# A change to a kernel

A Trainium2 kernel in raw Bass. Each change is traced through the code before it is run; then its result is given, and at the end why.

## The inputs

From the reference program:

~~~python
kernel_name = 'mk_cond_seq_d2_seqx_r8_be7c54'
~~~

The reference program's inputs, by name, type and shape:

~~~text
x: float32 [4, 256, 128]
cond_1024: float32 [4, 128]
L0_cond_norm1_w: float32 [128]
L0_cond_film1_w: float32 [128, 256]
L0_cond_film1_b: float32 [256]
L0_cond_q_w: float32 [128, 128]
L0_cond_q_b: float32 [128]
L0_cond_k_w: float32 [128, 128]
L0_cond_k_b: float32 [128]
L0_cond_v_w: float32 [128, 128]
L0_cond_v_b: float32 [128]
L0_cond_proj_w: float32 [128, 128]
L0_cond_proj_b: float32 [128]
L0_cond_norm2_w: float32 [128]
L0_cond_film2_w: float32 [128, 256]
L0_cond_film2_b: float32 [256]
L0_cond_mlp_w1: float32 [128, 512]
L0_cond_mlp_b1: float32 [512]
L0_cond_mlp_w2: float32 [512, 128]
L0_cond_mlp_b2: float32 [128]
L1_cond_W_ada: float32 [128, 128]
L1_cond_b_ada: float32 [128]
L1_cond_ln1_g: float32 [128]
L1_cond_ln1_b: float32 [128]
L1_cond_Wqkv: float32 [3072, 128]
L1_cond_qn_g: float32 [64]
L1_cond_qn_b: float32 [64]
L1_cond_kn_g: float32 [64]
L1_cond_kn_b: float32 [64]
L1_cond_Wout: float32 [128, 1024]
L1_cond_mlp_g: float32 [128]
L1_cond_mlp_b: float32 [128]
L1_cond_Wgate: float32 [8, 128]
L1_cond_fc1s: float32 [8, 512, 128]
L1_cond_b1s: float32 [8, 512]
L1_cond_fc2s: float32 [8, 128, 512]
L1_cond_b2s: float32 [8, 128]
~~~

## The kernel

This version passes the check below. Parts that the changes do not touch are left out, as marked.

~~~python
import concourse.bass as bass
from concourse import mybir
from contextlib import ExitStack
B, N, D = 4, 256, 128
TOK = B * N
P = 128
NT = TOK // P
TB = N // P
FF = 4 * D
FC = FF // P
H, HD = 16, 64
NP = H // 2
UP = 2 * B
E, DD = 8, 512
EC = DD // P
CAP = TOK // E
GR = P // E
VD = HD + 1
EPS0, EPS1 = 1e-6, 1e-5
SCALE0 = float(D) ** -0.5
COLS = {}
for _name, _n in (("norm1_w", 1), ("film1_b", 2), ("q_b", 1), ("k_b", 1), ("v_b", 1), ("norm2_w", 1),
                  ("film2_b", 2), ("mlp_b1", FC), ("b_ada", 1), ("ln1_g", 1), ("ln1_b", 1), ("qn_g", 1),
                  ("qn_b", 1), ("kn_g", 1), ("kn_b", 1), ("mlp_g", 1), ("mlp_b", 1), ("b1s", E * EC)):
    COLS[_name] = sum(n for _, n in COLS.values()), _n
NCOL = sum(n for _, n in COLS.values())
SHIFTS = [28] + list(range(24, -1, -4))
# ... lines 28 to 33 stand in the diff
WOUT_PARTS = {3: [(0, 0), (0, 1)], 9: [(1, 5), (1, 6)], **{s: [(1, s - 4), (0, s - 2)] for s in range(4, 9)}}
HALVES = ((0, 0), (0, 1), (1, 0))
def in_range(p, dp):
# ... lines 37 to 48 stand in the diff
    for p in range(NP - 2, NP):
        for s in range(2, 2 + UP):
            slot_(p, s)
def conditioned_sequence_kernel(nc, x, cols, cond, film1_w, film2_w, wqkvp0, w_ada, mlp_w1, mlp_w2, rows,
                                wqkv, wout, wgate, fc1, fc2, b2s, const32, consti, constm, out):
    f32, bf16, f16, i32 = mybir.dt.float32, mybir.dt.bfloat16, mybir.dt.float16, mybir.dt.int32
    ALU, ACT, AX = mybir.AluOpType, mybir.ActivationFunctionType, mybir.AxisListType
    ds = bass.ds
    ctx = ExitStack()
    with ctx:
# ... lines 59 to 62 left out
        PS = ctx.enter_context(nc.psum_tensor("banks", [P, 8, 512], f32))
        cols_sb = sb("cols_sb", [P, NCOL])
        cond_sb = sb("cond_sb", [P, B])
        film_w = [sb("film1_sb", [P, 2 * D]), sb("film2_sb", [P, 2 * D])]
        w0 = sb("w0", [P, 4, D])
        wada_sb = sb("wada_sb", [P, D])
# ... lines 69 to 71 left out
        wout_sb = sb("wout_sb", [P, NP, D])
        wgate_sb = sb("wgate_sb", [P, E])
        fc1_sb = sb("fc1_sb", [P, E, DD])
        wqkv_sb = fc1_sb[:, :, :].rearrange("p e c -> p (e c)")[:, 0:NP * 3 * P].rearrange(
            "p (a g c) -> p a g c", a=NP, g=3)
        wqkv16 = sb("wqkv16", [P, 2, NP, 3 * P], f16)
# ... lines 78 to 85 left out
        ident = c32[:, 0:P]
        mhalf = sb("mhalf", [P, 2 * 4])
        def col(name, i=0):
            o = COLS[name][0] + i
            return cols_sb[:, o:o + 1]
        x0 = y_out = sb("x0_out", [P, NT, D])
        x2 = sb("x2", [P, NT, D])
        x3 = sb("x3", [P, NT, D])
        xn = [sb(f"xn{i}", [P, NT, D]) for i in range(2)]
        hT0 = sb("hT0", [P, TOK])
        hT = [hT0, hT0, hT0]
        h16 = sb("h16", [P, 2, TOK], f16)
# ... lines 98 to 101 left out
        stats = sb("stats", [P, 2, NT, 6])
        mv = sb("mv", [P, 2, NT, 2])
        silu = sb("silu", [P, 4, B])
        film1c = sb("film1c", [P, 2])
        fA = [sb("fA0", [P, B]), sb("fA1", [P, B])]
        fB = [sb(f"fB{i}", [P, B]) for i in range(3)]
        qbs = sb("qbs", [P, 1])
# ... lines 109 to 125 left out
        v0, xpb, x1, x1b, oT0 = (rows_of(part(i)) if i < 4 else part(i) for i in range(5))
# ... lines 127 to 131 left out
        wsum = sb("wsum", [P, NP, 4])
        wmean = sb("wmean", [P, NP, 4])
        qg8 = sb("qg8", [P, 2])
        qk_raw = sb("qk_raw", [P, NT, 2 * P])
        qk_sq = sb("qk_sq", [P, TB, 2 * P])
        qk_ss = sb("qk_ss", [P, 8])
        qk_var = sb("qk_var", [P, 8])
        qk_rs = sb("qk_rs", [P, 8])
        qT = sb("qT", [P, B, N])
        kT = sb("kT", [P, B, N])
        vv = sb("vv", [P, 2, NT, 2, VD], f16)
# ... lines 143 to 175 left out
        film_in, l0_in, mlp_in, qkvw_in, out_in, fc_in, const_in = (
            sem(n) for n in ("film_in", "l0_in", "mlp_in", "qkvw_in", "out_in", "fc_in", "const_in"))
        film_mm, silu_exp, silu_rdy, film_rdy = (sem(n) for n in ("film_mm", "silu_exp", "silu_rdy", "film_rdy"))
        ada_mm = sem("ada_mm")
        mhalf_rdy, xpb_rdy, x1b_rdy, ones_rdy, wsum_rdy, wc_rdy, w16_rdy, h16_rdy = (
            sem(n) for n in ("mhalf_rdy", "xpb_rdy", "x1b_rdy", "ones_rdy", "wsum_rdy", "wc_rdy", "w16_rdy",
                             "h16_rdy"))
        ph_rdy, v_copied = sem("ph_rdy"), sem("v_copied")
        ss_rdy, rs_rdy, xn_rdy, t_done, h_rdy = ([sem(f"{n}{i}") for i in range(4)] for n in
                                                 ("ss_rdy", "rs_rdy", "xn_rdy", "t_done", "h_rdy"))
        qkv0_mm, qk0_rdy, v0_rdy, s0_mm, nm0_rdy, exp0_rdy, pn0_rdy, pt0_mm, pt0_rdy, o0_mm, o0_rdy, proj_mm, \
            x1_rdy, up_mm, gel_rdy, down_mm, x2_rdy = (sem(n) for n in (
# ... lines 188 to 190 left out
        qkv_mm, qkv_copied, sq_rdy, qkss_rdy, var_rdy, rs1_rdy, qkn_rdy, qkt_mm, qk_rdy = (
            sem(n) for n in ("qkv_mm", "qkv_copied", "sq_rdy", "qkss_rdy", "var_rdy", "rs1_rdy", "qkn_rdy",
# ... lines 193 to 210 left out
        w_all = wqkv_sb.rearrange("p a g c -> p (a g c)")
        w_half = [wqkv16[:, i, :, :].rearrange("p a c -> p (a c)") for i in range(2)]
        block = ctx.enter_context(nc.Block())
        @block.sync
        def _(sp):
            xv = x.rearrange("(t p) d -> p t d", p=P)
            for b in range(B):
                sp.dma_start(tiles(x0, b), tiles(xv, b)).then_inc(x_in[b], 16)
            sp.dma_start(w0[:, :, :], wqkvp0).then_inc(l0_in, 16)
            sp.dma_start(rows_sb[:, :, :], rows).then_inc(l0_in, 16)
            sp.dma_start(w1_sb[:, :], mlp_w1).then_inc(mlp_in, 16)
            sp.dma_start(w2_sb[:, :, :], mlp_w2).then_inc(mlp_in, 16)
            sp.dma_start(wqkv_sb[:, :, :, :], wqkv).then_inc(qkvw_in, 16)
# ... lines 224 to 229 left out
            sp.wait_ge(w16_rdy, 2)
# ... lines 231 to 237 left out
        def _(pool):
            steps = [0]
            def rstd(dst, tmp, src, scale, eps, done):
                n = src.shape[1]
                nc.gpsimd.tensor_scalar(tmp, src, scale, eps, ALU.mult, ALU.add).then_inc(pool_step, 1)
                steps[0] += 1
                pool.wait_ge(pool_step, steps[0])
                nc.gpsimd.tensor_tensor(dst, tmp, mhalf[:, 0:n], ALU.pow).then_inc(done, 1)
            nc.gpsimd.memset(mhalf[:, :], -0.5).then_inc(mhalf_rdy, 1)
            nc.gpsimd.memset(vv[:, 0, :, :, HD:VD], 1.0).then_inc(ones_rdy, 1)
# ... lines 248 to 294 stand in the diff
            nc.gpsimd.tensor_copy(xh[:, 0, :, :], xn[1][:, :, :]).then_inc(xh_rdy, 1)
            pool.wait_ge(xh_rdy, 1)
            nc.gpsimd.tensor_tensor(xh[:, 1, :, :], xn[1][:, :, :], xh[:, 0, :, :],
                                    ALU.subtract).then_inc(xh_rdy, 1)
        def wout_product(pe, mm, i, a):
            for t in range(4 * i, 4 * i + 4):
                pe.wait_ge(ot_rdy, 4 * a + t // TB + 1)
                last = mm(PS[:, 4 + i, (t % 4) * P:(t % 4 + 1) * P], oT[:, a, t * P:(t + 1) * P],
                          wout_sb[:, a, :], start=(a == 0 and t % 4 == 0), stop=(a == NP - 1),
                          skip_group_check=True)
            return last
        def experts_pe(pe, mm, tr):
            for i in range(2):
                wout_product(pe, mm, i, NP - 1).then_inc(wo_mm, 1)
            for i in range(2):
                pe.wait_ge(x3_rdy, i + 1)
                for t in range(4):
                    last = tr(PS[:, 2 + i, t * P:(t + 1) * P], x3[:, 4 * i + t, :], ident)
                last.then_inc(x3t_mm, 1)
            for i in range(2):
                pe.wait_ge(x3t_rdy, i + 1)
                for t in range(4 * i, 4 * i + 4):
                    last = mm(PS[:, 0, t * E:(t + 1) * E], x3T[:, t * P:(t + 1) * P], wgate_sb[:, :],
# ... lines 318 to 320 left out
            for t in range(NT):
                last = tr(PS[:, 5 + t // 4, (t % 4) * P:(t % 4 + 1) * P],
                          gx[:, t, :, :].rearrange("p e j -> p (e j)"), ident)
# ... lines 324 to 326 left out
            tr(PS[:, 7, 0:P], gx2[:, :, :, :].rearrange("p e t j -> p (e t j)"), ident).then_inc(gt_mm, 1)
            with pe.Fori(0, NR) as r:
                pe.wait_ge(ok_rdy, r + 1)
                mm(PS[:, 4, 0:1], blockb[:, :], okb[:, :], start=True, stop=True).then_inc(k_mm, 1)
            pe.wait_ge(tie_rdy, 1)
            mm(PS[:, 5, 0:1], cm[:, 1, :], cnt[:, 1:2], start=True, stop=False)
            mm(PS[:, 5, 0:1], cm[:, 2, :], cnt[:, 2:3], start=False, stop=True).then_inc(tie_mm, 1)
            pe.wait_ge(off_rdy, 1)
            mm(PS[:, 6, 0:1], cm[:, 2, :], cnt[:, 3:4], start=True, stop=True).then_inc(off_mm, 1)
            pe.wait_ge(slot_rdy, 1)
            tr(PS[:, 7, 0:P], slot[:, :], ident).then_inc(slot_mm, 1)
# ... lines 338 to 359 left out
            for e in range(E + 2):
# ... lines 361 to 367 left out
                if 1 <= e <= E:
# ... lines 369 to 374 left out
                    for c in range(EC):
                        last = mm(PS[:, 4 + f % 2, 0:D], hid[:, f % 2, c, :], fc2_sb[:, f, c, :],
                                  start=(c == 0), stop=(c == EC - 1))
                    last.then_inc(fc2_mm, 1)
                if e >= 2:
                    f = e - 2
                    pe.wait_ge(y_rdy, f + 1)
                    for t in range(NT):
                        for j in range(2):
                            last = mm(PS[:, 6 + t // 4, (t % 4) * D:(t % 4 + 1) * D],
# ... lines 385 to 392 left out
        def _(pe):
            mm, tr = nc.tensor.matmul, nc.tensor.transpose
            pe.wait_ge(film_in, 64)
            for i in range(2):
                for j in range(2):
                    o = 4 * (2 * i + j)
                    last = mm(PS[:, 7, o:o + B], film_w[i][:, j * D:(j + 1) * D], cond_sb[:, :],
# ... lines 400 to 417 stand in the diff
                h = hT[0][:, b * N:(b + 1) * N]
                mm(PS[:, 4 + b, 0:N], w0[:, 0, :], h, start=True, stop=True)
                mm(PS[:, 4 + b, N:2 * N], w0[:, 1, :], h, start=True, stop=True)
                for t in range(TB):
# ... lines 422 to 434 stand in the diff
                    for t in range(TB):
# ... lines 436 to 463 stand in the diff
                        last = mm(PS[:, b, t * P:(t + 1) * P],
# ... lines 465 to 473 stand in the diff
                wait(pe, exp_rdy, u - 1)
                hs = slice(hh * HD, (hh + 1) * HD)
                for t in range(TB):
                    last = mm(PS[:, s % 2, t * N:(t + 1) * N], qT[hs, b, t * P:(t + 1) * P], kT[hs, b, :],
                              start=True, stop=True)
                last.then_inc(s_mm, 1)
            def one(p):
# ... lines 481 to 497 stand in the diff
                u = UP * p + s
                pe.wait_ge(exp_rdy, u + 1)
                wait(pe, pt_rdy, u - 1)
                for m in range(TB):
                    for t in range(TB):
                        last = tr(PS[:, 2 + s % 2, m * N + t * P:m * N + (t + 1) * P],
                                  pr[:, s % 2, t, m * P:(m + 1) * P], ident)
                last.then_inc(pt_mm, 1)
            def turn_qk(p, b):
                g = 4 * p + b
                pe.wait_ge(qkn_rdy, g + 1)
                wait(pe, qk_rdy, g)
                for i in range(2):
                    for t in range(TB):
                        last = tr(PS[:, 5, i * N + t * P:i * N + (t + 1) * P], qk_raw[:, b * TB + t, i * P:(i + 1) * P],
                                  ident)
                last.then_inc(qkt_mm, 1)
            def values(p, s):
                u, b, hh = UP * p + s, (s % UP) // 2, s % 2
                pe.wait_ge(pt_rdy, u + 1)
                wait(pe, o_rdy, u)
                for t in range(TB):
                    for m in range(TB):
                        for n, (i, j) in enumerate(HALVES):
                            last = mm(PS[:, 6, t * VD:(t + 1) * VD], pT[:, s % 2, i, m, t * P:(t + 1) * P],
                                      vv[:, j, b * TB + m, hh, :], start=(m == 0 and n == 0),
                                      stop=(m == TB - 1 and n == 2))
                last.then_inc(pv_mm, 1)
            def turn_out(p, b):
                g = 4 * p + b
                pe.wait_ge(o_rdy, 2 * g + 2)
                if isinstance(p, int):
                    wait(pe, ot_rdy, g)
# ... lines 531 to 542 stand in the diff
                        turn_qk(p + dp, b)
                if s in (3, 5, 7, 9) and in_range(p, 0):
                    turn_out(p, (s - 3) // 2)
                if has_unit(p, s - 1):
                    values(p, s - 1)
                if in_range(p, 1):
                    make_qkv(p + 1, s - 2)
                elif s > 2:
                    pe.wait_ge(out_in, 64)
                    pe.wait_ge(v_copied, NT * NP)
                    if s > 3:
# ... lines 554 to 560 stand in the diff
            av = nc.scalar.activation
            act.dma_start(cols_sb[:, :], cols).then_inc(film_in, 16)
            act.dma_start(cond_sb[:, :], cond).then_inc(film_in, 16)
            act.dma_start(film_w[0][:, :], film1_w).then_inc(film_in, 16)
            act.dma_start(film_w[1][:, :], film2_w).then_inc(film_in, 16)
            act.dma_start(c32[:, :], const32).then_inc(const_in, 16)
# ... lines 567 to 615 stand in the diff
                act.wait_ge(nm_rdy, u + 1)
                wait(act, pt_mm, u - 1)
                for t in range(TB):
                    last = av(pr[:, s % 2, t, :], PS[:, s % 2, t * N:(t + 1) * N], ACT.Exp,
                              bias=nm[:, s % 2, t:t + 1])
                last.then_inc(exp_rdy, 1)
            def norm_qk(p, b):
                g = 4 * p + b
                act.wait_ge(qkt_mm, g + 1)
                av(qT[:, b, :], PS[:, 5, 0:N], ACT.Identity, scale=qg8[:, 0:1], bias=qg8[:, 1:2])
                av(kT[:, b, :], PS[:, 5, N:2 * N], ACT.Identity, scale=col("kn_g"),
                   bias=col("kn_b")).then_inc(qk_rdy, 1)
            def copy_out(p, b):
                g = 4 * p + b
                act.wait_ge(ot_mm, g + 1)
                pp = slice(p, p + 1) if isinstance(p, int) else ds(p, 1)
                av(oT[:, pp, b * N:(b + 1) * N], PS[:, 7, 0:N], ACT.Copy).then_inc(ot_rdy, 1)
            def copy_high(p, s):
                u = UP * p + s
                act.wait_ge(pt_mm, u + 1)
                wait(act, pv_mm, u - 1)
                av(pT[:, s % 2, 0, :, :], PS[:, 2 + s % 2, :].rearrange("p (m n) -> p m n", n=N),
                   ACT.Copy).then_inc(ph_rdy, 1)
            def slot_(p, s):
                if has_unit(p, s):
                    copy_high(p, s)
                if has_unit(p, s + 1):
                    exps(p, s + 1)
                if in_range(p, 1):
                    copy_qkv(p + 1, s - 2)
                for s0, dp, b in TURN_SLOTS:
                    if s == s0 and in_range(p, dp):
# ... lines 648 to 656 stand in the diff
            act.wait_ge(lsub_rdy, 1)
            av(lexp[:, :, :], lsub[:, :, :], ACT.Exp).then_inc(lexp_rdy, 1)
            for i in range(2):
                act.wait_ge(gt_mm, i + 1)
                av(V[:, 512 * i:512 * (i + 1)], PS[:, 5 + i, :], ACT.Copy).then_inc(v_rdy, 1)
            act.wait_ge(nmr_rdy, 1)
            for t in range(NT):
                last = av(xn[1][:, t, :], x3[:, t, :], ACT.Identity, scale=rs[3][:, t:t + 1], bias=nmr[:, t:t + 1])
            last.then_inc(xn3_rdy, 1)
            def copy_slots(t):
                act.wait_ge(oht_mm, t + 1)
                av(ohT[:, :, t * P:(t + 1) * P], PS[:, 2 + t % 4, :].bitcast(bf16).rearrange(
                    "p (e n) -> p e n", e=E), ACT.Copy).then_inc(oht_rdy, 1)
            for t in range(NT - 1):
                copy_slots(t)
            for i in range(2):
                act.wait_ge(gath_mm, i + 1)
                av(gT[:, 4 * i:4 * i + 4, :], PS[:, i, :].rearrange("p (e c) -> p e c", c=CAP), ACT.Identity,
                   scale=col("mlp_g"), bias=col("mlp_b")).then_inc(g_rdy, 1)
            copy_slots(NT - 1)
            for e in range(E):
# ... lines 678 to 680 left out
                for c in range(EC):
                    last = av(hid[:, e % 2, c, :], PS[:, e % 2, c * CAP:(c + 1) * CAP], ACT.Gelu_apprx_tanh,
                              bias=col("b1s", e * EC + c))
                last.then_inc(hid_rdy, 1)
        @block.vector
        def _(dve):
            ts, tt, stt = nc.vector.tensor_scalar, nc.vector.tensor_tensor, nc.vector.scalar_tensor_tensor
            red, cp = nc.vector.tensor_reduce, nc.vector.tensor_copy
            steps = [0]
            def link(ins):
# ... lines 691 to 696 stand in the diff
                    if n >= 2 or i:
                        dve.wait_ge(dve_step, steps[0])
                    last = nc.vector.tensor_tensor_reduce(out=sq[:, t, :], in0=src[:, n, :], in1=src[:, n, :],
                                                          scale=1.0, scalar=0.0, op0=ALU.mult, op1=ALU.add,
                                                          accum_out=ss[i][:, n:n + 1])
                last.then_inc(ss_rdy[i], 1)
            def scaled(i, src, dst, b):
                dve.wait_ge(rs_rdy[i], b + 1)
                for t in range(TB):
# ... lines 706 to 754 stand in the diff
                   ALU.add).then_inc(x1_rdy, 1)
                dve.wait_ge(x1_rdy, b + 1)
                if b:
                    dve.wait_ge(ss_rdy[1], b)
# ... lines 759 to 774 stand in the diff
                   ALU.add).then_inc(x2_rdy, 1)
                dve.wait_ge(x2_rdy, b + 1)
# ... lines 777 to 783 stand in the diff
                    n = b * TB + t
# ... lines 785 to 791 stand in the diff
                dve.wait_ge(h16_rdy, 2 * b + 1)
                tt(h16[:, 1, b * N:(b + 1) * N], h, h16[:, 0, b * N:(b + 1) * N], ALU.subtract).then_inc(h16_rdy, 1)
            def row_max(p, s):
                u = UP * p + s
                dve.wait_ge(s_mm, u + 1)
                wait(dve, exp_rdy, u - 1)
                red(nm[:, s % 2, :], PS[:, s % 2, :].rearrange("p (t m) -> p t m", m=N), AX.X, ALU.max,
                    negate=True).then_inc(nm_rdy, 1)
            def copy_low(p, s):
                u = UP * p + s
                dve.wait_ge(ph_rdy, u + 1)
                tt(pT[:, s % 2, 1, :, :], PS[:, 2 + s % 2, :].rearrange("p (m n) -> p m n", n=N),
                   pT[:, s % 2, 0, :, :], ALU.subtract).then_inc(pt_rdy, 1)
# ... lines 805 to 814 stand in the diff
                dve.wait_ge(qkss_rdy, g + 1)
                wait(dve, rs1_rdy, g)
                ts(qk_var[:, :], qk_ss[:, :], 1.0 / HD, EPS1, ALU.mult, ALU.add).then_inc(var_rdy, 1)
            def normalize(p, s):
                u, b, hh = UP * p + s, (s % UP) // 2, s % 2
                dve.wait_ge(pv_mm, u + 1)
                o = PS[:, 6, 0:TB * VD].rearrange("p (t c) -> p t c", c=VD)
                nc.vector.reciprocal(rec[:, s % 2, :], o[:, :, HD]).then_inc(rec_rdy, 1)
                dve.wait_ge(rec_rdy, u + 1)
                tt(on[:, b * TB:(b + 1) * TB, hh * HD:(hh + 1) * HD], o[:, :, 0:HD],
                   rec[:, s % 2, :].unsqueeze(2).broadcast_to([P, TB, HD]), ALU.mult).then_inc(o_rdy, 1)
# ... lines 826 to 841 stand in the diff
                   x2[:, 4 * i:4 * i + 4, :], ALU.add).then_inc(x3_rdy, 1)
            dve.wait_ge(x3_rdy, 2)
            for t in range(NT):
                last = row_stats(1, x3, t)
# ... lines 846 to 848 left out
            link(red(lmax[:, :], lg, AX.X, ALU.max))
            tt(lsub[:, :, :], lg, lmax[:, :].unsqueeze(2).broadcast_to([P, NT, E]), ALU.subtract).then_inc(lsub_rdy, 1)
            dve.wait_ge(lexp_rdy, 1)
            link(red(lsum[:, :], lexp[:, :, :], AX.X, ALU.add))
            link(nc.vector.reciprocal(lrec[:, :], lsum[:, :]))
            link(tt(gate[:, :, :].rearrange("p e t -> p t e"), lexp[:, :, :],
                    lrec[:, :].unsqueeze(2).broadcast_to([P, NT, E]), ALU.mult))
            cp(gx[:, :, :, :], gate[:, :, :].rearrange("p e t -> p t e").unsqueeze(3).broadcast_to([P, NT, E, GR]))\
                .then_inc(gx_rdy, 1)
            cp(gx2[:, :, :, :], gate[:, :, :].unsqueeze(3).broadcast_to([P, E, NT, 2])).then_inc(gx_rdy, 1)
            cp(g3[:, :, :, 0], gate[:, :, :]).then_inc(g3_rdy, 1)
            dve.wait_ge(g3_rdy, 1)
            link(tt(gr[:, 0, :, :], gate[:, :, :], g3[:, :, :, 0], ALU.subtract))
            cp(g3[:, :, :, 1], gr[:, 0, :, :]).then_inc(g3_rdy, 1)
            dve.wait_ge(g3_rdy, 2)
            link(tt(gr[:, 1, :, :], gr[:, 0, :, :], g3[:, :, :, 1], ALU.subtract))
            cp(g3[:, :, :, 2], gr[:, 1, :, :]).then_inc(g3_rdy, 1)
            cp(iotab[:, :], c32[:, P:2 * P]).then_inc(constb_rdy, 1)
            cp(identb[:, :], ident).then_inc(constb_rdy, 1)
            dve.wait_ge(out_in, 64)
            link(cp(blockb[:, :], cm[:, 0, :]))
            dve.wait_ge(rs_rdy[3], 1)
            stt(nmr[:, :], mv[:, 1, :, 0], -1.0, rs[3][:, :], ALU.mult, ALU.mult).then_inc(nmr_rdy, 1)
# ... lines 872 to 877 left out
            with dve.Fori(0, NR) as r:
# ... lines 879 to 882 left out
                ts(okb[:, :], cnt[:, 0:1], float(CAP), None, ALU.is_ge).then_inc(ok_rdy, 1)
                tt(prefix[:, :], prefix[:, :], digit[:, :], ALU.bitwise_or).then_inc(prefix_rdy, 1)
                dve.wait_ge(prefix_rdy, r + 1)
                tt(trial[:, :], prefix[:, :], ci[:, ds(r + 1, 1)], ALU.bitwise_or).then_inc(trial_rdy, 1)
# ... lines 887 to 891 left out
                tt(thr[:, :], trial[:, :], digit[:, :], ALU.bitwise_or).then_inc(thr_rdy, 1)
# ... lines 893 to 895 left out
            ts(eq[:, :], V2[:, :], kth, None, ALU.is_equal, ALU.add, accum_out=cnt[:, 2:3]).then_inc(tie_rdy, 1)
# ... lines 897 to 901 left out
            stt(mask[:, :], gt[:, :], 0.0, sel[:, :], ALU.add, ALU.add, accum_out=cnt[:, 3:4]).then_inc(off_rdy, 1)
# ... lines 903 to 905 left out
            stt(slot[:, :], scan2[:, :], PS[:, 6, 0:1], mask[:, :], ALU.add, ALU.mult).then_inc(slot_rdy, 1)
# ... lines 907 to 916 left out
            tt(b2_sb[:, :, :], b2_sb[:, :, :], wsel[:, :].unsqueeze(2).broadcast_to([P, E, D]),
               ALU.mult).then_inc(b2w_rdy, 1)
            dve.wait_ge(b2w_rdy, 1)
            for f in range(E):
# ... lines 921 to 928 left out
                tt(y2[:, f % 2, 1, :], y, y2[:, f % 2, 0, :], ALU.subtract).then_inc(y_rdy, 1)
            for i in range(2):
                dve.wait_ge(sum_mm, i + 1)
                tt(y_out[:, 4 * i:4 * i + 4, :], PS[:, 6 + i, :].rearrange("p (t d) -> p t d", d=D),
                   x3[:, 4 * i:4 * i + 4, :], ALU.add).then_inc(out_rdy, 1)
def kernel(**inputs):
# ... lines 935 to 951 left out
    tile_of, first = part % GR // 2, (part % 2 == 0)[:, None]
# ... lines 953 to 973 left out
~~~

## The check

Each version is built for the chip and then run in the instruction-level simulator with its race detector on. The run must end, and the outputs must be finite and agree with the reference within bounds. A version can fail by a data race, a semaphore race, a deadlock, NaN or inf, wrong values, a read of memory that it has not written, or a refusal by the build. The simulator fills memory that was never written with NaN and refuses most reads of bytes that still belong to an earlier tile.

## Change 1, to the kernel above

~~~diff
--- before.py
+++ after.py
@@ -28,6 +28,9 @@
 NR = len(SHIFTS)
 CONST32 = {"ident": (0, P), "iota": (P, P), "step": (2 * P, NR)}
 NCONST = 2 * P + NR
+STAGES = 30
+MEAN_WAVE, CENTRE_WAVE, HIGH_WAVE, LOW_WAVE = 9, 10, 18, 22
+WAVES = STAGES + (1 + UP) // 2 + 1
 NORM_SLOTS = [(2 * b + 2, 1, b) for b in range(B)]
 SUM_SLOTS = [(2 * b + 3, 1, b) for b in range(B)]
 TURN_SLOTS = [(2 * b + 5, 1, b) for b in range(B - 1)] + [(3, 0, B - 1)]
@@ -37,12 +40,21 @@
     return not isinstance(p, int) or 0 <= p + dp < NP
 def has_unit(p, s):
     return not isinstance(p, int) or 0 <= UP * p + s < UP * NP
+def qkv_bank(p, t):
+    return 3 if isinstance(p, int) and p == 0 and t % 2 == 0 else 4
 def wait(eng, semaphore, value):
     if not isinstance(value, int) or value > 0:
         eng.wait_ge(semaphore, value)
-def run_pairs(eng, slot_):
-    for s in range(2, 2 + UP):
-        slot_(-1, s)
+def run_layers(eng, stages, once, slot_):
+    for w in range(WAVES):
+        for k, work in reversed(stages):
+            if 0 <= w - k < B:
+                work(w - k)
+        if w in once:
+            once[w]()
+        for s in range(2, 2 + UP):
+            if w == STAGES + (s - 1) // 2:
+                slot_(-1, s)
     with eng.Fori(0, NP - 2) as p:
         for s in range(2, 2 + UP):
             slot_(p, s)
@@ -248,47 +260,54 @@
             nc.gpsimd.memset(vv[:, 1, :, :, HD:VD], 0.0).then_inc(ones_rdy, 1)
             nc.gpsimd.memset(zero[:, :], 0.0).then_inc(ones_rdy, 1)
             pool.wait_ge(mhalf_rdy, 1)
-            for b in range(B):
+            def norm0(b):
                 pool.wait_ge(ss_rdy[0], b + 1)
                 sl = slice(b * TB, (b + 1) * TB)
                 rstd(rs[0][:, sl], var[0][:, sl], ss[0][:, sl], 1.0 / D, EPS0, rs_rdy[0])
-            pool.wait_ge(l0_in, 32)
-            for b in range(B):
+            def add_proj_b(b):
+                pool.wait_ge(l0_in, 32)
                 pool.wait_ge(x_in[b], 16)
                 nc.gpsimd.tensor_tensor(tiles(xpb, b), tiles(x0, b),
                                         rows_sb[:, 0:1, :].broadcast_to([P, TB, D]), ALU.add).then_inc(xpb_rdy, 1)
-            pool.wait_ge(wsum_rdy, 1)
-            nc.gpsimd.tensor_tensor(wqkv_sb[:, :, 0:2, :].rearrange("p a g (h c) -> p a (g h) c", c=HD),
-                                    wqkv_sb[:, :, 0:2, :].rearrange("p a g (h c) -> p a (g h) c", c=HD),
-                                    wmean[:, :, :].unsqueeze(3).broadcast_to([P, NP, 4, HD]),
-                                    ALU.add).then_inc(wc_rdy, 1)
-            for b in range(B):
+            def centre_weights():
+                pool.wait_ge(wsum_rdy, 1)
+                nc.gpsimd.tensor_tensor(wqkv_sb[:, :, 0:2, :].rearrange("p a g (h c) -> p a (g h) c", c=HD),
+                                        wqkv_sb[:, :, 0:2, :].rearrange("p a g (h c) -> p a (g h) c", c=HD),
+                                        wmean[:, :, :].unsqueeze(3).broadcast_to([P, NP, 4, HD]),
+                                        ALU.add).then_inc(wc_rdy, 1)
+            def norm1(b):
                 sl = slice(b * TB, (b + 1) * TB)
                 pool.wait_ge(ss_rdy[1], b + 1)
                 rstd(rs[1][:, sl], var[1][:, sl], ss[1][:, sl], 1.0 / D, EPS0, rs_rdy[1])
+            def add_mlp_b2(b):
                 pool.wait_ge(x1_rdy, b + 1)
                 nc.gpsimd.tensor_tensor(tiles(x1b, b), tiles(x1, b),
                                         rows_sb[:, 1:2, :].broadcast_to([P, TB, D]), ALU.add).then_inc(x1b_rdy, 1)
-            for b in range(B):
+            def norm2(b):
                 sl = slice(b * TB, (b + 1) * TB)
                 pool.wait_ge(ss_rdy[2], b + 1)
                 rstd(rs[2][:, sl], var[2][:, sl], mv[:, 0, sl, 1], 1.0, EPS1, rs_rdy[2])
-            def slot_(p, s, late=True, early=True):
+            def slot_(p, s):
                 for s0, dp, b in NORM_SLOTS:
                     if s != s0 or not in_range(p, dp):
                         continue
                     g = 4 * p + 4 * dp + b
-                    pool.wait_ge(qkv_copied, 2 * g + 2)
                     raw = qk_raw[:, b * TB:(b + 1) * TB, :]
-                    nc.gpsimd.tensor_tensor(qk_sq[:, :, :], raw, raw, ALU.mult).then_inc(sq_rdy, 1)
+                    first = isinstance(p, int) and p < 0
+                    if not first:
+                        pool.wait_ge(qkv_copied, 2 * g + 2)
+                        nc.gpsimd.tensor_tensor(qk_sq[:, :, :], raw, raw, ALU.mult).then_inc(sq_rdy, 1)
                     pool.wait_ge(var_rdy, g + 1)
                     nc.gpsimd.tensor_tensor(qk_rs[:, :], qk_var[:, :], mhalf[:, :], ALU.pow).then_inc(rs1_rdy, 1)
+                    if first:
+                        continue
                     pool.wait_ge(rs1_rdy, g + 1)
                     nc.gpsimd.tensor_tensor(
                         raw.rearrange("p t (h c) -> p (t h) c", c=HD),
                         raw.rearrange("p t (h c) -> p (t h) c", c=HD),
                         qk_rs[:, :].unsqueeze(2).broadcast_to([P, 4 * TB, HD]), ALU.mult).then_inc(qkn_rdy, 1)
-            run_pairs(pool, slot_)
+            run_layers(pool, ((1, norm0), (5, add_proj_b), (17, norm1), (20, add_mlp_b2), (25, norm2)),
+                       {CENTRE_WAVE: centre_weights}, slot_)
             pool.wait_ge(ss_rdy[3], 1)
             rstd(rs[3][:, :], var[3][:, :], mv[:, 1, :, 1], 1.0, EPS1, rs_rdy[3])
             pool.wait_ge(xn3_rdy, 1)
@@ -400,18 +419,17 @@
                               start=True, stop=True)
             last.then_inc(film_mm, 1)
             pe.wait_ge(const_in, 32)
-            def transposes(i, src, bank):
-                for b in range(B):
-                    pe.wait_ge(xn_rdy[i], b + 1)
-                    for t in range(TB):
-                        last = tr(PS[:, bank(b), t * P:(t + 1) * P], src[:, b * TB + t, :], ident)
-                    last.then_inc(t_done[i], 1)
-            transposes(0, xn[0], lambda b: b)
-            pe.wait_ge(silu_rdy, 1)
-            pe.wait_ge(film_rdy, 1)
-            mm(PS[:, 7, 0:B], wada_sb[:, :], silu[:, 3, :], start=True, stop=True).then_inc(ada_mm, 1)
-            pe.wait_ge(l0_in, 32)
-            for b in range(B):
+            def transposes(i, src, bank0, b):
+                pe.wait_ge(xn_rdy[i], b + 1)
+                for t in range(TB):
+                    last = tr(PS[:, bank0 + b, t * P:(t + 1) * P], src[:, b * TB + t, :], ident)
+                last.then_inc(t_done[i], 1)
+            def ada():
+                pe.wait_ge(silu_rdy, 1)
+                pe.wait_ge(film_rdy, 1)
+                mm(PS[:, 7, 0:B], wada_sb[:, :], silu[:, 3, :], start=True, stop=True).then_inc(ada_mm, 1)
+            def qkv0(b):
+                pe.wait_ge(l0_in, 32)
                 pe.wait_ge(h_rdy[0], b + 1)
                 if b == B - 1:
                     pe.wait_ge(film_rdy, 2)
@@ -422,13 +440,13 @@
                     last = mm(PS[:, b, t * P:(t + 1) * P], h[:, t * P:(t + 1) * P], w0[:, 2, :],
                               start=True, stop=True)
                 last.then_inc(qkv0_mm, 1)
-            for b in range(B):
+            def scores0(b):
                 pe.wait_ge(qk0_rdy, b + 1)
                 for t in range(TB):
                     last = mm(PS[:, 4 + b, t * N:(t + 1) * N], qT0[:, b * N + t * P:b * N + (t + 1) * P],
                               kT0[:, b * N:(b + 1) * N], start=True, stop=True)
                 last.then_inc(s0_mm, 1)
-            for b in range(B):
+            def turn_probs0(b):
                 pe.wait_ge(pn0_rdy, b + 1)
                 pe.wait_ge(v0_rdy, b + 1)
                 for m in range(TB):
@@ -436,28 +454,27 @@
                         last = tr(PS[:, b, m * N + t * P:m * N + (t + 1) * P], pn0[:, b, t, m * P:(m + 1) * P],
                                   ident)
                 last.then_inc(pt0_mm, 1)
-            for b in range(B):
+            def values0(b):
                 pe.wait_ge(pt0_rdy, b + 1)
                 for m in range(TB):
                     last = mm(PS[:, 4 + b, 0:N], v0[:, b * TB + m, :], pT0[:, b, m, :],
                               start=(m == 0), stop=(m == TB - 1))
                 last.then_inc(o0_mm, 1)
-            for b in range(B):
+            def project0(b):
                 pe.wait_ge(o0_rdy, b + 1)
                 for t in range(TB):
                     last = mm(PS[:, b, t * P:(t + 1) * P], oT0[:, b * N + t * P:b * N + (t + 1) * P], w0[:, 3, :],
                               start=True, stop=True)
                 last.then_inc(proj_mm, 1)
-            transposes(1, xn[1], lambda b: 4 + b)
-            pe.wait_ge(mlp_in, 32)
-            for b in range(B):
+            def mlp_up(b):
+                pe.wait_ge(mlp_in, 32)
                 pe.wait_ge(h_rdy[1], b + 1)
                 for c in range(FC):
                     last = mm(PS[:, b + 4 * (c // 2), (c % 2) * N:(c % 2 + 1) * N], w1_sb[:, c * P:(c + 1) * P],
                               hT[1][:, b * N:(b + 1) * N], start=True, stop=True)
                     if c % 2:
                         last.then_inc(up_mm, 1)
-            for b in range(B):
+            def mlp_down(b):
                 pe.wait_ge(gel_rdy, b + 1)
                 for t in range(TB):
                     for c in range(FC):
@@ -465,9 +482,6 @@
                                   gel[:, c, b * N + t * P:b * N + (t + 1) * P], w2_sb[:, c, :],
                                   start=(c == 0), stop=(c == FC - 1))
                 last.then_inc(down_mm, 1)
-            transposes(2, xn[0], lambda b: 4 + b)
-            pe.wait_ge(w16_rdy, 2)
-            pe.wait_ge(h16_rdy, 2 * B)
             def scores(p, s, b, hh):
                 u = UP * p + s
                 pe.wait_ge(qk_rdy, 4 * (p + s // UP) + b + 1)
@@ -481,17 +495,24 @@
                 return slice(p, p + 1) if isinstance(p, int) else ds(p, 1)
             def make_qkv(p, t):
                 g = NT * p + t
-                wait(pe, v_copied, g)
-                if isinstance(p, int) and g == 0:
-                    pe.wait_ge(qkv_copied, 1)
                 nt, np_ = (t + 1) % NT, p + (t + 1) // NT
+                first = isinstance(p, int) and p <= 0
+                if first:
+                    wait(pe, v_copied, g - 1)
+                    if g >= 1:
+                        pe.wait_ge(qkv_copied, g)
+                    if np_ == 0:
+                        pe.wait_ge(h16_rdy, 2 * (nt // TB) + 2)
+                else:
+                    wait(pe, v_copied, g)
+                bank = qkv_bank(p, t)
                 if in_range(np_, 0):
                     for n, (i, j) in enumerate(HALVES):
-                        last = mm(PS[:, 4, 0:2 * P], h16[:, i, nt * P:(nt + 1) * P],
+                        last = mm(PS[:, bank, 0:2 * P], h16[:, i, nt * P:(nt + 1) * P],
                                   wqkv16[:, j, one(np_), 0:2 * P], start=(n == 0), stop=(n == 2))
                 if in_range(p, 0):
                     for n, (i, j) in enumerate(HALVES):
-                        last = mm(PS[:, 4, 2 * P:3 * P], h16[:, i, t * P:(t + 1) * P],
+                        last = mm(PS[:, bank, 2 * P:3 * P], h16[:, i, t * P:(t + 1) * P],
                                   wqkv16[:, j, one(p), 2 * P:3 * P], start=(n == 0), stop=(n == 2))
                 last.then_inc(qkv_mm, 1)
             def turn_probs(p, s):
@@ -531,12 +552,17 @@
                 for t in range(TB):
                     last = tr(PS[:, 7, t * P:(t + 1) * P], on[:, b * TB + t, :], ident)
                 last.then_inc(ot_mm, 1)
-            pe.wait_ge(ones_rdy, 3)
-            make_qkv(-1, NT - 1)
+            def first_qk():
+                pe.wait_ge(w16_rdy, 2)
+                pe.wait_ge(x2_rdy, B)
+                make_qkv(-1, NT - 1)
             def slot_(p, s):
                 if has_unit(p, s + 1):
                     scores(p, s + 1, (s + 1) % UP // 2, (s + 1) % 2)
                 if has_unit(p, s):
+                    if isinstance(p, int) and p < 0:
+                        pe.wait_ge(ones_rdy, 3)
+                        pe.wait_ge(v_copied, NT - 1)
                     turn_probs(p, s)
                 for s0, dp, b in TURN_SLOTS:
                     if s == s0 and in_range(p, dp):
@@ -554,7 +580,10 @@
                         pe.wait_ge(qk_rdy, 4 * NP)
                     for i, a in WOUT_PARTS[s]:
                         wout_product(pe, mm, i, a)
-            run_pairs(pe, slot_)
+            run_layers(pe, ((3, lambda b: transposes(0, xn[0], 0, b)), (5, qkv0), (7, scores0), (11, turn_probs0),
+                            (13, values0), (15, project0), (19, lambda b: transposes(1, xn[1], 4, b)),
+                            (21, mlp_up), (23, mlp_down), (27, lambda b: transposes(2, xn[0], 4, b))),
+                       {4: ada, STAGES - 1: first_qk}, slot_)
             experts_pe(pe, mm, tr)
         @block.scalar
         def _(act):
@@ -567,49 +596,53 @@
             act.dma_start(wada_sb[:, :], w_ada).then_inc(const_in, 16)
             act.wait_ge(film_in, 64)
             av(silu[:, 0, :], cond_sb[:, :], ACT.Exp, scale=-1.0).then_inc(silu_exp, 1)
-            def turned(i, bank, scale, bias):
-                for b in range(B):
-                    act.wait_ge(t_done[i], b + 1)
-                    av(hT[i][:, b * N:(b + 1) * N], PS[:, bank(b), 0:N], ACT.Identity, scale=scale(b),
-                       bias=bias(b)).then_inc(h_rdy[i], 1)
-            act.wait_ge(film_rdy, 1)
-            turned(0, lambda b: b, lambda b: fA[0][:, b:b + 1], lambda b: fB[0][:, b:b + 1])
-            for b in range(B):
+            def turned(i, bank0, scale, bias, b):
+                act.wait_ge(t_done[i], b + 1)
+                av(hT[i][:, b * N:(b + 1) * N], PS[:, bank0 + b, 0:N], ACT.Identity, scale=scale,
+                   bias=bias).then_inc(h_rdy[i], 1)
+            def film0(b):
+                act.wait_ge(film_rdy, 1)
+                turned(0, 0, fA[0][:, b:b + 1], fB[0][:, b:b + 1], b)
+            def film1(b):
+                turned(1, 4, fA[1][:, b:b + 1], fB[1][:, b:b + 1], b)
+            def affine1(b):
+                act.wait_ge(film_rdy, 3)
+                turned(2, 4, col("ln1_g"), fB[2][:, b:b + 1], b)
+            def bias_qk0(b):
                 act.wait_ge(qkv0_mm, b + 1)
                 av(qT0[:, b * N:(b + 1) * N], PS[:, 4 + b, 0:N], ACT.Identity, scale=SCALE0, bias=qbs[:, :])
                 av(kT0[:, b * N:(b + 1) * N], PS[:, 4 + b, N:2 * N], ACT.Identity,
                    bias=col("k_b")).then_inc(qk0_rdy, 1)
-            for b in range(B):
+            def exps0(b):
                 act.wait_ge(nm0_rdy, b + 1)
                 for t in range(TB):
                     last = av(p0[:, b, t, :], PS[:, 4 + b, t * N:(t + 1) * N], ACT.Exp, bias=nm0[:, b, t:t + 1],
                               accum_out=sum0[:, b, t:t + 1])
                 last.then_inc(exp0_rdy, 1)
-            for b in range(B):
+            def bias_v0(b):
                 act.wait_ge(o0_mm, b + 1)
                 av(oT0[:, b * N:(b + 1) * N], PS[:, 4 + b, 0:N], ACT.Identity, bias=col("v_b")).then_inc(o0_rdy, 1)
-            act.wait_ge(wc_rdy, 1)
-            av(w_half[0], w_all, ACT.Copy).then_inc(w16_rdy, 1)
-            turned(1, lambda b: 4 + b, lambda b: fA[1][:, b:b + 1], lambda b: fB[1][:, b:b + 1])
-            for b in range(B):
+            def high_weights():
+                act.wait_ge(wc_rdy, 1)
+                av(w_half[0], w_all, ACT.Copy).then_inc(w16_rdy, 1)
+            def gelu0(b):
                 for c in range(FC):
                     if c % 2 == 0:
                         act.wait_ge(up_mm, 2 * b + c // 2 + 1)
                     last = av(gel[:, c, b * N:(b + 1) * N], PS[:, b + 4 * (c // 2), (c % 2) * N:(c % 2 + 1) * N],
                               ACT.Gelu, bias=col("mlp_b1", c))
                 last.then_inc(gel_rdy, 1)
-            act.wait_ge(film_rdy, 3)
-            turned(2, lambda b: 4 + b, lambda b: col("ln1_g"), lambda b: fB[2][:, b:b + 1])
             def copy_qkv(p, t):
                 g = NT * p + t
                 act.wait_ge(qkv_mm, g + 2)
                 nt, np_ = (t + 1) % NT, p + (t + 1) // NT
+                bank = qkv_bank(p, t)
                 if in_range(np_, 0):
-                    last = av(qk_raw[:, nt, :], PS[:, 4, 0:2 * P], ACT.Copy)
+                    last = av(qk_raw[:, nt, :], PS[:, bank, 0:2 * P], ACT.Copy)
                 if not in_range(p, 0):
                     last.then_inc(qkv_copied, 1)
                     return
-                av(vv[:, 0, t, :, 0:HD], PS[:, 4, 2 * P:3 * P].rearrange("p (h c) -> p h c", c=HD),
+                av(vv[:, 0, t, :, 0:HD], PS[:, bank, 2 * P:3 * P].rearrange("p (h c) -> p h c", c=HD),
                    ACT.Copy).then_inc(qkv_copied, 1)
             def exps(p, s):
                 u = UP * p + s
@@ -648,9 +681,9 @@
                         norm_qk(p + dp, b)
                 if s in (3, 5, 7, 9) and in_range(p, 0):
                     copy_out(p, (s - 3) // 2)
-            act.wait_ge(ones_rdy, 3)
-            copy_qkv(-1, NT - 1)
-            run_pairs(act, slot_)
+            run_layers(act, ((4, film0), (6, bias_qk0), (9, exps0), (14, bias_v0), (20, film1), (22, gelu0),
+                             (28, affine1)),
+                       {HIGH_WAVE: high_weights, STAGES - 1: lambda: copy_qkv(-1, NT - 1)}, slot_)
             for i in range(2):
                 act.wait_ge(x3t_mm, i + 1)
                 av(x3T[:, 512 * i:512 * (i + 1)], PS[:, 2 + i, :], ACT.Copy).then_inc(x3t_rdy, 1)
@@ -691,6 +724,9 @@
                 ins.then_inc(dve_step, 1)
                 steps[0] += 1
                 dve.wait_ge(dve_step, steps[0])
+            def row_stats(i, src, n):
+                link(nc.vector.bn_stats(stats[:, i, n, :], src[:, n, :]))
+                return nc.vector.bn_aggr(mv[:, i, n, :], stats[:, i, n, :])
             def squares(i, src, b):
                 for t in range(TB):
                     n = b * TB + t
@@ -706,49 +742,56 @@
                     n = b * TB + t
                     last = ts(dst[:, n, :], src[:, n, :], rs[i][:, n:n + 1], None, ALU.mult)
                 last.then_inc(xn_rdy[i], 1)
-            for b in range(B):
+            def squares0(b):
                 dve.wait_ge(x_in[b], 16)
                 if b:
                     dve.wait_ge(ss_rdy[0], b)
                 squares(0, x0, b)
-            dve.wait_ge(silu_exp, 1)
-            link(ts(silu[:, 1, :], silu[:, 0, :], 1.0, None, ALU.add))
-            link(nc.vector.reciprocal(silu[:, 2, :], silu[:, 1, :]))
-            tt(silu[:, 3, :], cond_sb[:, :], silu[:, 2, :], ALU.mult).then_inc(silu_rdy, 1)
-            ts(film1c[:, 0:1], col("film1_b", 0), 1.0, None, ALU.add)
-            ts(film1c[:, 1:2], col("film2_b", 0), 1.0, None, ALU.add)
-            link(ts(qbs[:, :], col("q_b"), SCALE0, None, ALU.mult))
-            dve.wait_ge(film_mm, 1)
-            for i in range(2):
-                ts(fA[i][:, :], PS[:, 7, 8 * i:8 * i + B], film1c[:, i:i + 1], col(f"norm{i + 1}_w"), ALU.add,
-                   ALU.mult)
-                last = ts(fB[i][:, :], PS[:, 7, 8 * i + 4:8 * i + 4 + B], col(f"film{i + 1}_b", 1), None, ALU.add)
-            last.then_inc(film_rdy, 1)
-            for b in range(B):
-                scaled(0, x0, xn[0], b)
-            dve.wait_ge(ada_mm, 1)
-            ts(fB[2][:, :], PS[:, 7, 0:B], col("b_ada"), col("ln1_b"), ALU.add, ALU.add).then_inc(film_rdy, 1)
-            for b in range(B):
+            def film():
+                dve.wait_ge(silu_exp, 1)
+                link(ts(silu[:, 1, :], silu[:, 0, :], 1.0, None, ALU.add))
+                link(nc.vector.reciprocal(silu[:, 2, :], silu[:, 1, :]))
+                tt(silu[:, 3, :], cond_sb[:, :], silu[:, 2, :], ALU.mult).then_inc(silu_rdy, 1)
+                ts(film1c[:, 0:1], col("film1_b", 0), 1.0, None, ALU.add)
+                ts(film1c[:, 1:2], col("film2_b", 0), 1.0, None, ALU.add)
+                link(ts(qbs[:, :], col("q_b"), SCALE0, None, ALU.mult))
+                dve.wait_ge(film_mm, 1)
+                for i in range(2):
+                    ts(fA[i][:, :], PS[:, 7, 8 * i:8 * i + B], film1c[:, i:i + 1], col(f"norm{i + 1}_w"), ALU.add,
+                       ALU.mult)
+                    last = ts(fB[i][:, :], PS[:, 7, 8 * i + 4:8 * i + 4 + B], col(f"film{i + 1}_b", 1), None,
+                              ALU.add)
+                last.then_inc(film_rdy, 1)
+            def shift1():
+                dve.wait_ge(ada_mm, 1)
+                ts(fB[2][:, :], PS[:, 7, 0:B], col("b_ada"), col("ln1_b"), ALU.add, ALU.add).then_inc(film_rdy, 1)
+                ts(qg8[:, 0:1], col("qn_g"), HD ** -0.5, None, ALU.mult)
+                ts(qg8[:, 1:2], col("qn_b"), HD ** -0.5, None, ALU.mult).then_inc(film_rdy, 1)
+            def copy_v0(b):
                 dve.wait_ge(qkv0_mm, b + 1)
                 cp(tiles(v0, b), PS[:, b, 0:N].rearrange("p (t d) -> p t d", d=D)).then_inc(v0_rdy, 1)
-            for b in range(B):
+            def row_max0(b):
                 dve.wait_ge(s0_mm, b + 1)
                 red(nm0[:, b, :], PS[:, 4 + b, :].rearrange("p (t m) -> p t m", m=N), AX.X, ALU.max,
                     negate=True).then_inc(nm0_rdy, 1)
-            for b in range(B):
+            def normalize0(b):
                 dve.wait_ge(exp0_rdy, b + 1)
                 link(nc.vector.reciprocal(rec0[:, b, :], sum0[:, b, :]))
                 for t in range(TB):
                     last = ts(pn0[:, b, t, :], p0[:, b, t, :], rec0[:, b, t:t + 1], None, ALU.mult)
                 last.then_inc(pn0_rdy, 1)
-            for b in range(B):
+            def copy_probs0(b):
                 dve.wait_ge(pt0_mm, b + 1)
                 cp(pT0[:, b, :, :], PS[:, b, :].rearrange("p (t m) -> p t m", m=N)).then_inc(pt0_rdy, 1)
-            dve.wait_ge(qkvw_in, 16)
-            link(red(wsum[:, :, :], wqkv_sb[:, :, 0:2, :].rearrange("p a g (h c) -> p a (g h) c", c=HD), AX.X,
-                     ALU.add))
-            ts(wmean[:, :, :], wsum[:, :, :], -1.0 / HD, None, ALU.mult).then_inc(wsum_rdy, 1)
-            for b in range(B):
+            def mean_weights():
+                dve.wait_ge(qkvw_in, 16)
+                link(red(wsum[:, :, :], wqkv_sb[:, :, 0:2, :].rearrange("p a g (h c) -> p a (g h) c", c=HD), AX.X,
+                         ALU.add))
+                ts(wmean[:, :, :], wsum[:, :, :], -1.0 / HD, None, ALU.mult).then_inc(wsum_rdy, 1)
+            def low_weights():
+                dve.wait_ge(w16_rdy, 1)
+                tt(w_half[1], w_all, w_half[0], ALU.subtract).then_inc(w16_rdy, 1)
+            def residual1(b):
                 dve.wait_ge(proj_mm, b + 1)
                 dve.wait_ge(xpb_rdy, b + 1)
                 tt(tiles(x1, b), PS[:, b, 0:N].rearrange("p (t d) -> p t d", d=D), tiles(xpb, b),
@@ -759,16 +802,7 @@
                 else:
                     dve.wait_ge(ss_rdy[0], B)
                 squares(1, x1, b)
-            for b in range(B):
-                scaled(1, x1, xn[1], b)
-            ts(qg8[:, 0:1], col("qn_g"), HD ** -0.5, None, ALU.mult)
-            ts(qg8[:, 1:2], col("qn_b"), HD ** -0.5, None, ALU.mult).then_inc(film_rdy, 1)
-            dve.wait_ge(w16_rdy, 1)
-            tt(w_half[1], w_all, w_half[0], ALU.subtract).then_inc(w16_rdy, 1)
-            def row_stats(i, src, n):
-                link(nc.vector.bn_stats(stats[:, i, n, :], src[:, n, :]))
-                return nc.vector.bn_aggr(mv[:, i, n, :], stats[:, i, n, :])
-            for b in range(B):
+            def residual2(b):
                 dve.wait_ge(down_mm, b + 1)
                 dve.wait_ge(x1b_rdy, b + 1)
                 tt(tiles(x2, b), PS[:, b, 0:N].rearrange("p (t d) -> p t d", d=D), tiles(x1b, b),
@@ -777,7 +811,7 @@
                 for t in range(TB):
                     last = row_stats(0, x2, b * TB + t)
                 last.then_inc(ss_rdy[2], 1)
-            for b in range(B):
+            def normed2(b):
                 dve.wait_ge(rs_rdy[2], b + 1)
                 dve.wait_ge(t_done[0], b + 1)
                 for t in range(TB):
@@ -785,7 +819,7 @@
                     last = ts(xn[0][:, n, :], x2[:, n, :], mv[:, 0, n, 0:1], rs[2][:, n:n + 1], ALU.subtract,
                               ALU.mult)
                 last.then_inc(xn_rdy[2], 1)
-            for b in range(B):
+            def halve_input(b):
                 dve.wait_ge(h_rdy[2], b + 1)
                 h = hT[2][:, b * N:(b + 1) * N]
                 cp(h16[:, 0, b * N:(b + 1) * N], h).then_inc(h16_rdy, 1)
@@ -805,10 +839,19 @@
             def copy_v_low(p, t):
                 g = NT * p + t
                 dve.wait_ge(qkv_copied, g + 2)
-                tt(vv[:, 1, t, :, 0:HD], PS[:, 4, 2 * P:3 * P].rearrange("p (h c) -> p h c", c=HD),
+                tt(vv[:, 1, t, :, 0:HD], PS[:, qkv_bank(p, t), 2 * P:3 * P].rearrange("p (h c) -> p h c", c=HD),
                    vv[:, 0, t, :, 0:HD], ALU.subtract).then_inc(v_copied, 1)
-            def sum_squares(p, b):
+            def scale_qk(b):
+                dve.wait_ge(rs1_rdy, b + 1)
+                raw = qk_raw[:, b * TB:(b + 1) * TB, :].rearrange("p t (h c) -> p (t h) c", c=HD)
+                tt(raw, raw, qk_rs[:, :].unsqueeze(2).broadcast_to([P, 4 * TB, HD]), ALU.mult).then_inc(qkn_rdy, 1)
+            def sum_squares(p, b, first):
                 g = 4 * p + b
+                raw = qk_raw[:, b * TB:(b + 1) * TB, :]
+                if first:
+                    dve.wait_ge(qkv_copied, 2 * g + 2)
+                    wait(dve, var_rdy, g)
+                    tt(qk_sq[:, :, :], raw, raw, ALU.mult).then_inc(sq_rdy, 1)
                 dve.wait_ge(sq_rdy, g + 1)
                 red(qk_ss[:, :], qk_sq[:, :, :].rearrange("p t (h c) -> p (t h) c", c=HD), AX.X,
                     ALU.add).then_inc(qkss_rdy, 1)
@@ -826,16 +869,23 @@
             def slot_(p, s):
                 if has_unit(p, s + 1):
                     row_max(p, s + 1)
+                first = isinstance(p, int) and p < 0
                 for s0, dp, b in SUM_SLOTS:
                     if s == s0 and in_range(p, dp):
-                        sum_squares(p + dp, b)
+                        if first and b:
+                            scale_qk(b - 1)
+                        sum_squares(p + dp, b, first)
                 if has_unit(p, s - 1):
                     normalize(p, s - 1)
                 if has_unit(p, s):
                     copy_low(p, s)
                 if in_range(p, 1):
                     copy_v_low(p + 1, s - 2)
-            run_pairs(dve, slot_)
+            run_layers(dve, ((0, squares0), (2, lambda b: scaled(0, x0, xn[0], b)), (6, copy_v0), (8, row_max0),
+                             (10, normalize0), (12, copy_probs0), (16, residual1),
+                             (18, lambda b: scaled(1, x1, xn[1], b)), (24, residual2), (26, normed2),
+                             (29, halve_input)),
+                       {3: film, 5: shift1, MEAN_WAVE: mean_weights, LOW_WAVE: low_weights}, slot_)
             for i in range(2):
                 dve.wait_ge(wo_mm, i + 1)
                 tt(x3[:, 4 * i:4 * i + 4, :], PS[:, 4 + i, :].rearrange("p (t d) -> p t d", d=D),
~~~

### Trace

1. Hunks in the diff's order.
- Constants: STAGES=30, wave numbers, WAVES = 30 + 9//2 + 1 = 35.
- `qkv_bank`: bank 3 for integer p == 0 and even t, otherwise bank 4. `run_layers` replaces `run_pairs`.
- Pool: the layer loops become stages. For p = -1 the squaring and the scaling of `qk_raw` leave the engine (`sq_rdy`, `qkn_rdy`).
- PE: layer loops become stages over banks 0 to 7. `make_qkv` gets waits for integer p <= 0 and the new bank. `first_qk` is added. `slot_` gets waits on `ones_rdy` and `v_copied` before `turn_probs`.
- ACT: stages, `copy_qkv` by bank, and the `ones_rdy` wait is removed.
- DVE: stages, `shift1` with `qg8`, `scale_qk`, `sum_squares(first)`, `copy_v_low` by bank.

2. Wave schedule. Stage k handles b at wave k+b, later stages first, then `once`, then slots. Slot s of p = -1 falls at wave 30 + (s-1)//2: s=2 at 30, s=3,4 at 31, s=5,6 at 32, s=7,8 at 33, s=9 at 34. The last wave is 34 and WAVES is 35, so all eight slots are emitted.

3. Early banks: can a staged writer overtake a reader? `transposes(0,..)` writes bank b and `film0` reads it. `qkv0` waits `h_rdy[0]` >= b+1 before writing banks b and 4+b. Bank 7 holds film, then ada. `ada` waits `film_rdy` >= 1, after `film` has read bank 7, and `qkv0(3)` waits `film_rdy` >= 2, after `shift1` has read it. `scores0` waits `qk0_rdy`, `turn_probs0` waits `v0_rdy` and `pn0_rdy`, and `values0` waits `pt0_rdy`. `mlp_up(b)` waits `h_rdy[1]`, which comes after `film1` read bank 4+b and after `x1` was built from bank b. `mlp_down(b)` waits `gel_rdy`. Every reuse stays inside one b's own chain, so this closes.

4. Shared SBUF. `hT` is one buffer for three layers. `film1(b)` waits `t_done[1]`, whose chain runs through `proj_mm` and hence behind `qkv0(b)`. `affine1(b)` waits `t_done[2]`, behind `down_mm`, behind `mlp_up(b)`. `normed2` writes `xn[0]` after `t_done[0]`. Closed.

5. Start of the pair phase. `transposes(2,..)` writes banks 4, 5, 6, 7 at waves 27 to 30. `first_qk` at wave 29 waits `w16_rdy` 2 and `x2_rdy` 4, so banks 0 to 3 have been read. `make_qkv(-1, 7)` has g = -1, nt = 0, np_ = 0 and waits `h16_rdy` >= 2, so `affine1(0)` has read bank 4. The first use of bank 5 is `turn_qk(0,0)` at s=5. It waits `qkn_rdy` >= 1, issued by DVE after `halve_input(3)`, so all `affine1` reads are finished. Closed.

6. Do banks 3 and 4 alternate safely? `make_qkv(0,0)` writes bank 3 (`x2_rdy` was met). `make_qkv(0,1)` writes bank 4 after `qkv_copied` >= 1, that is, after `copy_qkv(-1,7)`. `make_qkv(0,2)` writes bank 3 after `v_copied` >= 1 and `qkv_copied` >= 2, when both readers of t=0 are done. `make_qkv(0,5)` waits `v_copied` >= 4 and `qkv_copied` >= 5, which cover t=3 in bank 4. The `h16_rdy` needs are 4 at t=1, 6 at t=3, 8 at t=5, supplied at waves 30, 31, 32 on DVE before the matching slots. Closed as far as t=5.

7. The new `slot_` wait on PE: which v tiles exist when it is reached? The condition is `has_unit(p, s)`, that is 0 <= 8*(-1)+s, first true at s=8. The lines are `pe.wait_ge(ones_rdy, 3)`, `pe.wait_ge(v_copied, NT - 1)`, then `turn_probs(p, s)`. NT = 1024/128 = 8, so the wait asks for 7.
- Only `copy_v_low` increments `v_copied`, once per call, with p+1 = 0 and t = s-2 in these slots. The call at s=2 gives 1, and the call at s=7 (t=5) gives 6.
- The seventh is `copy_v_low(0,6)`. It waits `qkv_copied` >= g+2 = 8. Those eight are `copy_qkv(-1,7)` and `copy_qkv(0,0..6)`.
- `copy_qkv(0,6)` waits `qkv_mm` >= 8. Those eight are `make_qkv(-1,7)` and `make_qkv(0,0..6)`.
- `make_qkv(p + 1, s - 2)` with t=6 is issued at s=8, at the end of the same slot, after `turn_probs`, the turns and `values`.
PE therefore waits for 7 before it issues the matmul that the seventh needs. `qkv_mm` stays at 7, `qkv_copied` at 7, `v_copied` at 6.

8. Could another increment or an earlier issue break that cycle? `first_qk` covers t=7 of p = -1, which has no v part (`in_range(-1, 0)` is false), so it adds no `v_copied`. Waits sit in the PE's instruction stream and hold the instructions behind them. The Trainium skill's PSUM page says matmuls start and complete in program order, and its TensorE page limits reordering to LDWEIGHTS pulled ahead. `make_qkv(0,6)` cannot pass the wait. The value 7 would be attainable at s=9, where `turn_probs` writes bank 3, last used by t=6. At s=8 it writes bank 2.

9. Is the blocked wait actually reached? At s=7 `scores(-1, 8)` waits `qk_rdy` >= 1, from `norm_qk(0,0)` at s=5. That needs `qkt_mm` 1, hence `qkn_rdy` 1 from `scale_qk(0)` at s=5 on DVE, hence `rs1_rdy` 1 from Pool's s=2 turn on `var_rdy` 1, produced by `sum_squares(0,0)` at s=3 from `qkv_copied` >= 2. All are available. At s=7 DVE runs `scale_qk(1)` and `sum_squares(0,2)`, needing `qkv_copied` >= 6, met by t=4. PE gets through s=7 and stops at s=8.

10. Remaining places: `scale_qk`. `SUM_SLOTS` give b = 0..3 at s = 3,5,7,9, and `scale_qk(b - 1)` runs for b = 1,2,3, so it covers 0,1,2. Pool executes `continue` for all four b of p = -1, before its `qkn_rdy` increment. No printed call covers b=3, so `qkn_rdy` would reach only 3 where `turn_qk(0,3)` at s=3 of the loop's first trip waits for 4. The fourth increment would come from Pool's g=4, for another batch. This second fault lies behind the first in time.

11. Other new accesses. `qk_sq` is rewritten by DVE only after `wait(dve, var_rdy, g)`. Pool rewrites `qk_rs` after `var_rdy` >= b+2, which DVE raises after `scale_qk(b)` in its queue; the PSUM page calls the VectorE queue strict FIFO. The dropped `ones_rdy` wait on ACT concerns column HD only, while `copy_qkv` writes columns 0:HD. `qg8` is written in `shift1` at wave 5, and its last write raises `film_rdy` to 3, awaited in `affine1`. No earlier race appears.

12. Weighing. The circular wait of step 7 is met on every schedule, at slot 8 of p = -1, and nothing found fails before it. The missing `scale_qk(3)` of step 10 comes later. The expected first failure is PE stuck on `v_copied` >= 7, with ACT waiting on `qkv_mm`, DVE on `qkv_copied` or an upstream product, and Pool behind them: a deadlock.

Verdict before the run: it deadlocks (chance of passing: 3 in 100).

### Result

The version deadlocked.

~~~text
DeadlockException: Deadlock detected!
simulate(): machine quiescent with 14 timeline(s) still parked — deadlock:
  Core 0: PE waits for DVE, DVE waits for ACT, ACT waits for PE.
  The program has branches, so an instruction said to be still to come may never run.
  Core 0: PE is stuck at I-518 (EventSemaphore, just before kernel.py:524): v_copied (Sem125) is 6 and must be >= 7. DVE I-2872 (TensorTensor, kernel.py:842) would add 1, but comes 1 instruction after I-2870, where DVE is stuck; 17 more instructions would add to it.
  Core 0: DVE is stuck 
~~~

## Trying a fix

Step 7 found this: the PE line `pe.wait_ge(v_copied, NT - 1)` is the message's v_copied stuck at 6, needing 7. The wait can follow the slot, 6 then 7. Step 10's missing `scale_qk(3)` is mended too, after `sum_squares(0, 3)`.

~~~diff
--- before.py
+++ after.py
@@ -563,5 +563,5 @@
                     if isinstance(p, int) and p < 0:
                         pe.wait_ge(ones_rdy, 3)
-                        pe.wait_ge(v_copied, NT - 1)
+                        pe.wait_ge(v_copied, s - 2)
                     turn_probs(p, s)
                 for s0, dp, b in TURN_SLOTS:
@@ -882,4 +882,6 @@
                 if in_range(p, 1):
                     copy_v_low(p + 1, s - 2)
+                if first and s == 1 + UP:
+                    scale_qk(B - 1)
             run_layers(dve, ((0, squares0), (2, lambda b: scaled(0, x0, xn[0], b)), (6, copy_v0), (8, row_max0),
                              (10, normalize0), (12, copy_probs0), (16, residual1),
~~~

At slot 8 `turn_probs` writes bank 2 and 6 copies exist; at slot 9 it writes bank 3 and 7 cover t=6. The added `scale_qk(3)` waits for rs1_rdy 4, which Pool raises after var_rdy 4, so it ends, and Pool's next write of `qk_rs` waits for a later DVE increment. The risk left is SBUF sharing in left-out lines that the new stages may disturb and the deadlock hid; it looks small. Chance of passing: 85 in 100.

The patched version passed the check.

The run confirms that `s - 2` ends the circular wait and that no later fault stopped the check; nothing was run on a chip. It does not prove the `scale_qk(B - 1)` hunk alone. At slot 8 the wait for 6 is more order than bank 2 needs: it gives up the overlap of `turn_probs` with the copies of t=5. The forecast's doubt about left-out SBUF sharing was a guess.

## Why change 1 failed

The deciding rule, confirmed by the message, is that a wait holds the later instructions of its own engine. Before the change `make_qkv` wrote only bank 4, so `turn_probs` in banks 2 and 3 met no reader of v, and Pool made all four scalings of pair 0. A chip would hang too: the debugging page of the Trainium skill lists unsatisfiable semaphore waits as a cause.

The trace in hindsight. The forecast of a deadlock was right, and step 7 decided it. Step 12 is false in "with ACT waiting on `qkv_mm`": in slot 8 ACT runs `copy_high` first, so it stops at `pt_mm` >= 1, before `copy_qkv`. Step 7's chain through `copy_v_low(0,6)` is a true dependence, but `copy_low` stands in front of it on DVE and blocks first on `ph_rdy`. Step 10's second fault is real by the code. The patched version removes it together with the first, so no run shows its effect alone. The failing run settles steps 7 to 9. The pass of the patched version found no race at the places of steps 3 to 6 and 11. Step 3 is false in "Every reuse stays inside one b's own chain": bank 7 passes from `film` to `ada` to `qkv0(3)`, outside any one b's chain, though the two `film_rdy` waits that the step names do order it. Step 11 is false in "concerns column HD only": the third increment of `ones_rdy` is the memset of `zero`, whose reader is not printed.

To carry over. When a wait is added to the slots of a software-pipelined loop, count for each slot the increments that can arrive without anything that the waiting engine issues after the wait. If an increment that the wait needs depends, directly or through other engines, on an instruction behind the wait, in the same slot or a later one, the wait never ends.
